# A change to a kernel

A Trainium2 kernel in Tile. Each change is traced through the code before it is run; then its result is given, and at the end why.

## The inputs

From the reference program:

~~~python
kernel_name = 'mk_adaln_ffn_d1_seqx_r4_f74301'
_drawn_inputs = setup_inputs
def setup_inputs(seed: int=0):
    np.random.seed(seed)
    _w = jnp.asarray
    def _rec_inputs():
        import jax
        import jax.numpy as jnp
        _rk = jax.random.key(seed)
        x = -1.394e-06 + 0.9999 * jax.random.normal(jax.random.fold_in(_rk, 1), (16, 256, 512), jnp.float32)
        _lenS = 256 - jax.random.randint(jax.random.fold_in(_rk, 7), (16,), 0, max(1, 256 // 4) + 1, jnp.int32)
        _lenS2 = 256 - jax.random.randint(jax.random.fold_in(_rk, 8), (16,), 0, max(1, 256 // 4) + 1, jnp.int32)
        cond_2048 = -0.00499425 + 1.0058 * jax.random.normal(jax.random.fold_in(_rk, 11), (16, 512), jnp.float32)
        return (x, cond_2048)
    x, cond_2048 = _rec_inputs()
    def _L0_cond_setup():
        import jax, jax.numpy as jnp
        import numpy as np
        B, T, D = (16, 128, 512)
        key = jax.random.key(seed)
        k0, k1, k2, k3 = jax.random.split(key, 4)
        scale = 1.0 / np.sqrt(D)
        return {'initial_state': jax.random.normal(k0, (B, D), jnp.float32), 'inputs': jax.random.normal(k1, (B, T, D), jnp.float32), 'W_ih': jax.random.normal(k2, (D, 3 * D), jnp.float32) * scale, 'W_hh': jax.random.normal(k3, (D, 3 * D), jnp.float32) * scale, 'b_ih': jnp.zeros((3 * D,), jnp.float32), 'b_hh': jnp.zeros((3 * D,), jnp.float32)}
    _L0_cond_all = _L0_cond_setup()
    _L0_cond_in = {k: v for k, v in _L0_cond_all.items() if k in ('W_ih', 'W_hh', 'b_ih', 'b_hh')}
    del _L0_cond_all
    def _L0_ffn_setup():
        import jax, jax.numpy as jnp
        import numpy as np
        IN_F, OUT_F = (512, 512)
        N_EXPERTS, RANK, TOP_K = (8, 128, 2)
        key = jax.random.key(seed)
        k_x, k_r, k_a, k_b = jax.random.split(key, 4)
        hidden_states = jax.random.normal(k_x, (4, 1024, IN_F), dtype=jnp.float32)
        router_w = jax.random.normal(k_r, (IN_F, N_EXPERTS), dtype=jnp.float32) * IN_F ** (-0.5)
        Wa = jax.random.normal(k_a, (N_EXPERTS, IN_F, RANK), dtype=jnp.float32) * IN_F ** (-0.5)
        Wb = jax.random.normal(k_b, (N_EXPERTS, RANK, OUT_F), dtype=jnp.float32) * RANK ** (-0.5)
        return {'hidden_states': hidden_states, 'router_w': router_w, 'Wa': Wa, 'Wb': Wb}
    _L0_ffn_all = _L0_ffn_setup()
    _L0_ffn_in = {k: v for k, v in _L0_ffn_all.items() if k in ('router_w', 'Wa', 'Wb')}
    del _L0_ffn_all
    return {'x': x, 'cond_2048': cond_2048, 'L0_cond_W_ih': _L0_cond_in['W_ih'], 'L0_cond_W_hh': _L0_cond_in['W_hh'], 'L0_cond_b_ih': _L0_cond_in['b_ih'], 'L0_cond_b_hh': _L0_cond_in['b_hh'], 'L0_ffn_router_w': _L0_ffn_in['router_w'], 'L0_ffn_Wa': _L0_ffn_in['Wa'], 'L0_ffn_Wb': _L0_ffn_in['Wb']}
def setup_inputs(seed=0):
    import zlib
    import numpy as np
    out = dict(_drawn_inputs(seed))
    spreads = {'L0_cond_b_ih': (0.0, 0.1), 'L0_cond_b_hh': (0.0, 0.1)}
    factors = {}
    for name, (base, spread) in spreads.items():
        noise = np.random.default_rng([zlib.crc32(name.encode()), seed]).standard_normal(out[name].shape)
        drawn = base * np.exp(spread * noise) if base else spread * noise
        out[name] = jnp.asarray(drawn.astype(out[name].dtype))
    for name, factor in factors.items():
        out[name] = (out[name] * factor).astype(out[name].dtype)
    return out
~~~

## The kernel

This version passes the check below. Lines that stand in the diff are not repeated here, as marked.

~~~python
from contextlib import ExitStack
import concourse.bass as bass
import concourse.tile as tile
from concourse import mybir
from concourse.masks import make_identity, make_upper_triangular
from concourse._compat import with_exitstack
FP = mybir.dt.float32
I32 = mybir.dt.int32
SYNC = mybir.DependencyInfo(
    mybir.DependencyClass.Sync, mybir.DependencyReason.DATA
)
AF = mybir.ActivationFunctionType
ALU = mybir.AluOpType
AX = mybir.AxisListType
PSUM = bass.MemoryType.PSUM
P = 128
TS = 8
# ... lines 18 to 23 stand in the diff
    tc: tile.TileContext,
    x: bass.AP,
    cond: bass.AP,
    w_ih: bass.AP,
    w_hh: bass.AP,
    b_ih: bass.AP,
    b_hh: bass.AP,
    router_w: bass.AP,
    wa: bass.AP,
    wb: bass.AP,
# ... lines 34 to 39 stand in the diff
    NQ = P // 32
    NB = T // TS
    NM = TS // 2
    G = 3 * D
    HE = E // 2
    const = ctx.enter_context(tc.tile_pool(name="const", bufs=1))
    xp = ctx.enter_context(tc.tile_pool(name="xp", bufs=3))
    xtp = ctx.enter_context(tc.tile_pool(name="xtp", bufs=3))
    stp = ctx.enter_context(tc.tile_pool(name="stp", bufs=3))
    rwp = ctx.enter_context(tc.tile_pool(name="rwp", bufs=2))
    chk = ctx.enter_context(tc.tile_pool(name="chk", bufs=2))
    slb = ctx.enter_context(tc.tile_pool(name="slb", bufs=3))
    dram = ctx.enter_context(
        tc.tile_pool(name="dram", bufs=2, space=bass.MemoryType.DRAM)
    )
    dramc = ctx.enter_context(
        tc.tile_pool(name="dramc", bufs=1, space=bass.MemoryType.DRAM)
    )
    moe = ctx.enter_context(tc.tile_pool(name="moe", bufs=2))
    ps_g = ctx.enter_context(tc.tile_pool(name="ps_g", bufs=1, space=PSUM))
    ps_b = ctx.enter_context(tc.tile_pool(name="ps_b", bufs=4, space=PSUM))
    ps_r = ctx.enter_context(tc.tile_pool(name="ps_r", bufs=1, space=PSUM))
    def big(name):
        return ps_b.tile([P, 512], FP, tag="big", name=name)
    xs = {}
    def load_x(i):
        xt = xp.tile([P, NM, P], FP, tag="x", name=f"x_{i}")
# ... lines 67 to 82 stand in the diff
    bhh = const.tile([P, 2, P], FP, name="bhh")
    for j in range(NJ):
# ... lines 85 to 175 stand in the diff
        gates.append(g)
# ... lines 177 to 193 stand in the diff
                lhsT=xts[m][:, q, :],
                rhs=wih[:, q, :].rearrange("p (g j d) -> p g j d", g=3, j=NJ)[
                    :, :, j, :
                ],
                start=False,
                stop=(q == NQ - 1),
                skip_group_check=True,
# ... lines 201 to 232 stand in the diff
            self.n_slabs = (2 * P * k + (P - 1) * E) // P
# ... lines 234 to 241 stand in the diff
            self.scatters, self.loads = [], []
        def ranks(self):
# ... lines 244 to 299 stand in the diff
            self.t8, self.first, self.sv = t8, first, sv
# ... lines 301 to 340 stand in the diff
                    in_offset=None,
                    bounds_check=SM * P - 1,
                    oob_is_err=False,
                ).ins
                key = f"scatter_{self.c}"
                if self.scatters:
                    tc.declare_no_dep(ins, group=key, reason="different slots")
                tc.add_to_no_dep_group(key, ins)
                for name in x_users[self.c % 2]:
                    tc.add_manual_dep(ins, name, SYNC, reason="slots")
                self.scatters.append(ins.name)
        def tables(self):
            k = self.k
            PE = [[] for _ in range(6)] + [[("ranks",)]]
            AFTER = [[] for _ in range(7)]
            AFTER[6] = [("places",), ("fetch", 0), ("fetch", 1)]
            AFTER.append([("experts",)] + [("scatter", 0), ("scatter", 1)])
            for n in range(2, k, 2):
                AFTER[-1] += [("fetch", m) for m in (n, n + 1) if m < k]
                AFTER.append([("scatter", m) for m in (n, n + 1) if m < k])
            PE += [[] for _ in range(len(AFTER) - len(PE))]
            self.PE, self.AFTER = PE, AFTER
    class Route:
        def __init__(self, i, hist, rows, chunk, k):
            self.i, self.hist, self.rows = i, hist, rows
            self.chunk, self.k = chunk, k
        def keep(self):
            hd = dram.tile([B, TS, D], FP, tag="H", bufs=14, name=f"H_{self.i}")
# ... lines 369 to 388 stand in the diff
                )
            self.rt = rt
# ... lines 391 to 416 stand in the diff
            [("fetch",), ("soft0",)],
            [],
            [("norm",)],
            [("soft1",)],
            [("soft2",)],
        ]
    class Slab:
        def __init__(self, chunk, n):
            self.chunk, self.n = chunk, n
            self.name = f"{chunk.c}_{n}"
        def load(self):
# ... lines 428 to 434 stand in the diff
                    ),
                ).ins
                for name in ch.scatters:
                    tc.add_manual_dep(ins, name, SYNC, reason="slots")
# ... lines 439 to 451 stand in the diff
                    in_offset=bass.IndirectOffsetOnAxis(
                        ap=ch.wrow[:, n : n + 1], axis=0
                    ),
                    bounds_check=E * P - 1,
                    oob_is_err=False,
# ... lines 457 to 463 stand in the diff
        def down(self):
            ps = big(f"at_ps_{self.name}")
# ... lines 466 to 484 stand in the diff
            self.ps = ps
# ... lines 486 to 506 stand in the diff
                    in_offset=bass.IndirectOffsetOnAxis(
                        ap=ix[:, self.k : self.k + 1], axis=0
                    ),
                    bounds_check=ch.n_slabs * P - 1,
                    oob_is_err=False,
                )
                self.y.append(y)
        def add(self, n):
# ... lines 515 to 528 stand in the diff
            self.ps = {}
        def prep(self):
# ... lines 531 to 555 stand in the diff
            self.rt = rt
# ... lines 557 to 565 stand in the diff
        def soft3(self):
            i = self.i
            mask = moe.tile([P, E], FP, tag="mask", name=f"mask_b{i}")
            self.cb = moe.tile([P, E], FP, tag="cb", name=f"cb_b{i}")
            top2(i, self.ex, self.sm, mask, self.cb)
            self.a = moe.tile([P, E, R], FP, tag="a", bufs=1, name=f"a_{i}")
            self.aT = moe.tile([P, E, P], FP, tag="aT", bufs=1, name=f"aT_{i}")
        def down(self, s, q):
            if q == 0:
# ... lines 575 to 581 stand in the diff
                        "p e r -> p (e r)"
                    ),
                    start=(q == 0),
                    stop=(q == NQ - 1),
# ... lines 586 to 592 stand in the diff
            )
# ... lines 594 to 605 stand in the diff
        def up(self, e):
            if e == 0:
# ... lines 608 to 614 stand in the diff
                    start=(e == 0),
                    stop=(e == E - 1),
                )
# ... lines 618 to 625 stand in the diff
            [("down", 0, 0), ("down", 0, 1)],
            [("down", 0, 2), ("down", 0, 3)],
            [("down", 1, 0), ("down", 1, 1)],
            [("down", 1, 2), ("down", 1, 3), ("trans", 0)],
            [("trans", 1), ("up", 0), ("up", 1)],
            [("up", 2), ("up", 3)],
            [("up", 4), ("up", 5)],
            [("up", 6), ("up", 7)],
        ]
        AFTER = [
            [("prep",)],
            [("soft1",)],
            [("soft2",)],
            [("soft3",)],
            [("scale", 0)],
            [("evict", 0), ("scale", 1)],
            [("evict", 1)],
            [],
            [],
            [("store",)],
        ]
    def h_in(hist, t):
        return hist[:, t, :, 0:32] if t % 2 == 0 else hist[:, t, :, 16:48]
    def step(i, t, hT, hrow, rows):
# ... lines 650 to 656 stand in the diff
                    lhsT=hT[:, q, :],
                    rhs=whh[:, q, :].rearrange("p (g j d) -> p g j d", g=3, j=NJ)[
                        :, :, j, :
                    ],
                    start=False,
                    stop=(q == NQ - 1),
# ... lines 663 to 705 stand in the diff
    starts = {}
    end = 0
    ends = []
    for k in CHUNKS:
        end += k * TS
        ends.append(end)
    ready = [e + LAG for e in ends]
    until = ready[1:] + [ready[-1] + TS * CHUNKS[-1]]
    slabs = [(2 * P * k + (P - 1) * E) // P for k in CHUNKS]
    def at_step(n, make):
        starts.setdefault(n, []).append(make)
    chunks = []
    for c, k in enumerate(CHUNKS):
        at_step(ends[c] - k * TS, lambda c=c, k=k: chunks.append(Chunk(c, k)))
        for n in range(slabs[c]):
            at_step(
                ready[c] + n * (until[c] - ready[c]) // slabs[c],
                lambda c=c, n=n: agents.append(Slab(chunks[c], n)),
# ... lines 724 to 730 stand in the diff
            )
    def advance(phase):
        for g in agents:
            if phase == 0:
                g.age = getattr(g, "age", -1) + 1
            for what, *args in (g.PE, g.AFTER)[phase][g.age]:
# ... lines 737 to 748 stand in the diff
            now += 1
            m = i * NM + t // 2
            hT = step(i, t, hT, hrow, rows)
            if m + 1 < T // 2:
                for q in (0, 1) if t % 2 == 0 else (2, 3):
                    gate_in(m + 1, q)
            advance(0)
            hrow = back(hT, f"h_{i}_{t}")
            advance(1)
            if t % 2 == 0:
# ... lines 759 to 764 stand in the diff
            agents.append(Route(i, hists[i % 3], rows, ch, k))
            if k == ch.k - 1:
                ch.tables()
                agents.append(ch)
        else:
            agents.append(Moe(i, hists[i % 3]))
    while agents or starts:
        for make in starts.pop(now, []):
            make()
        now += 1
        advance(0)
        advance(1)
_INS = [
    "x",
    "cond_2048",
    "L0_cond_W_ih",
    "L0_cond_W_hh",
    "L0_cond_b_ih",
    "L0_cond_b_hh",
    "L0_ffn_router_w",
    "L0_ffn_Wa",
    "L0_ffn_Wb",
]
_OUTS = [((16, 256, 512), "float32")]
def kernel(**inputs):
    import numpy as _np
    import concourse.bacc as _bacc
    import concourse.tile as _tile
    from concourse import mybir as _mybir
    from concourse.bass_utils import run_bass_kernel_spmd as _run
    nc = _bacc.Bacc("TRN2", target_bir_lowering=False, num_devices=1)
    arrays, args = {}, []
    for name in _INS:
        a = _np.ascontiguousarray(inputs[name])
        arrays[f"in_{name}_dram"] = a
        args.append(
            nc.dram_tensor(
                f"in_{name}_dram", a.shape, _mybir.dt.from_np(a.dtype), kind="ExternalInput"
            ).ap()
        )
    for i, (shape, dtype) in enumerate(_OUTS):
        dt = _mybir.dt.from_np(_np.dtype(dtype))
        args.append(nc.dram_tensor(f"out_{i}_dram", shape, dt, kind="ExternalOutput").ap())
    with _tile.TileContext(nc) as tc:
        gru_moe_kernel(tc, *args)
    r = _run(nc, [arrays], core_ids=[0])
    got = tuple(r.results[0][f"out_{i}_dram"] for i in range(len(_OUTS)))
    return got[0]
~~~

## The check

Each version is built for the chip and then run in the instruction-level simulator with its race detector on. The run must end, and the outputs must be finite and agree with the reference within bounds. A version can fail by a data race, a semaphore race, a deadlock, NaN or inf, wrong values, a read of memory that it has not written, or a refusal by the build. The simulator fills memory that was never written with NaN and refuses most reads of bytes that still belong to an earlier tile. Tile gives a tile its slot at its first write; tiles of one tag take their slots in the order in which the code first writes them, while other ready work may be reordered; a deadlock over slots is found when the kernel is built.

## Change 1, to the kernel above

~~~diff
--- before.py
+++ after.py
@@ -18,6 +18,14 @@
 NG = 3
 CHUNKS = [6, 9, 7, 4, 2]
 LAG = 11
+class Pinned:
+    def __init__(self, tc, engine):
+        self.tc, self.engine = tc, engine
+    def __getattr__(self, op):
+        call = getattr(self.engine, op)
+        def pinned(*args, **kwargs):
+            return self.tc.keep_in_program_order(call(*args, **kwargs))
+        return pinned
 @with_exitstack
 def gru_moe_kernel(
     ctx: ExitStack,
@@ -34,6 +42,8 @@
     out: bass.AP,
 ):
     nc = tc.nc
+    pe, dve, act = (Pinned(tc, e) for e in (nc.tensor, nc.vector, nc.scalar))
+    pool, sp = (Pinned(tc, e) for e in (nc.gpsimd, nc.sync))
     B, T, D = x.shape
     E, _, R = wa.shape
     NJ = D // P
@@ -67,16 +77,16 @@
         for j in range(NJ):
             for s in range(2):
                 p0 = 32 * j + 16 * s
-                nc.sync.dma_start(
+                sp.dma_start(
                     xt[p0 : p0 + B],
                     x[:, i * TS + s : (i + 1) * TS : 2, j * P : (j + 1) * P],
                 )
         xs[i] = xt
     load_x(0)
     h0 = const.tile([P, P], FP, name="h0")
-    nc.vector.memset(h0, 0.0)
+    dve.memset(h0, 0.0)
     for j in range(NJ):
-        nc.scalar.dma_start(
+        act.dma_start(
             h0[32 * j + 16 : 32 * j + 32, :], cond[:, j * P : (j + 1) * P]
         )
     bias = const.tile([P, 4, P], FP, name="bias")
@@ -85,91 +95,90 @@
         q32 = slice(32 * j, 32 * j + 32)
         bi = b_ih.rearrange("(g j d) -> j g d", g=3, j=NJ)[j]
         bh = b_hh.rearrange("(g j d) -> j g d", g=3, j=NJ)[j]
-        nc.scalar.dma_start(bias[q32, 1:4, :], bi[None].broadcast_to([32, 3, P]))
-        nc.scalar.dma_start(bhh[q32], bh[None, 0:2].broadcast_to([32, 2, P]))
-        nc.scalar.dma_start(bias[q32, 0:1, :], bh[None, 2:3].broadcast_to([32, 1, P]))
-    nc.vector.tensor_add(bias[:, 1:3, :], bias[:, 1:3, :], bhh)
+        act.dma_start(bias[q32, 1:4, :], bi[None].broadcast_to([32, 3, P]))
+        act.dma_start(bhh[q32], bh[None, 0:2].broadcast_to([32, 2, P]))
+        act.dma_start(bias[q32, 0:1, :], bh[None, 2:3].broadcast_to([32, 1, P]))
     wih = const.tile([P, NQ, G], FP, name="wih")
     for j in range(NJ):
-        nc.sync.dma_start(
+        sp.dma_start(
             wih[32 * j : 32 * j + 32, :, :],
             w_ih[j * P : (j + 1) * P, :].rearrange("(q c) n -> c q n", c=32),
         )
     whh = const.tile([P, NQ, G], FP, name="whh")
     for j in range(NJ):
         src = w_hh[j * P : (j + 1) * P, :].rearrange("(q c) n -> c q n", c=32)
-        nc.sync.dma_start(whh[32 * j : 32 * j + 32, :, D:G], src[:, :, 0 : 2 * D])
-        nc.sync.dma_start(whh[32 * j : 32 * j + 32, :, 0:D], src[:, :, 2 * D : G])
+        sp.dma_start(whh[32 * j : 32 * j + 32, :, D:G], src[:, :, 0 : 2 * D])
+        sp.dma_start(whh[32 * j : 32 * j + 32, :, 0:D], src[:, :, 2 * D : G])
     load_x(1)
     wr_sb = const.tile([P, NQ, E], FP, name="wr_sb")
     wa_sb = const.tile([P, NQ, E, R], FP, name="wa_sb")
     for j in range(NJ):
-        nc.sync.dma_start(
+        sp.dma_start(
             wr_sb[32 * j : 32 * j + 32, :, :],
             router_w[j * P : (j + 1) * P, :].rearrange("(q c) e -> c q e", c=32),
         )
         for q in range(NQ):
             d0 = j * P + q * 32
-            nc.sync.dma_start(
+            sp.dma_start(
                 wa_sb[32 * j : 32 * j + 32, q, :, :],
                 wa[:, d0 : d0 + 32, :].rearrange("e c r -> c e r"),
             )
     wb_sb = const.tile([P, E, D], FP, name="wb_sb")
-    nc.sync.dma_start(wb_sb, wb.rearrange("e r f -> r e f"))
+    sp.dma_start(wb_sb, wb.rearrange("e r f -> r e f"))
     wa_rows = dramc.tile([E * P, NQ * R], FP, name="wa_rows")
     for e in range(E):
-        nc.sync.dma_start(
+        sp.dma_start(
             wa_rows[e * P : (e + 1) * P, :].rearrange("p (q r) -> p q r", q=NQ),
             wa_sb[:, :, e, :],
         )
     wb_rows = wb.rearrange("e r f -> (e r) f")
     zero = const.tile([P, 512], FP, name="zero")
-    nc.gpsimd.memset(zero, 0.0)
+    pool.memset(zero, 0.0)
     ones = const.tile([P, 1], FP, name="ones")
-    nc.gpsimd.memset(ones, 1.0)
+    pool.memset(ones, 1.0)
     half = const.tile([P, 1], FP, name="half")
-    nc.gpsimd.memset(half, 0.5)
+    pool.memset(half, 0.5)
     ident = const.tile([P, P], FP, name="ident")
     make_identity(nc, ident)
     upper = const.tile([P, P], FP, name="upper")
     make_upper_triangular(nc, upper, val=1.0, diag=False)
     ones_sq = const.tile([P, P], FP, name="ones_sq")
-    nc.gpsimd.memset(ones_sq, 1.0)
+    pool.memset(ones_sq, 1.0)
     KM = max(CHUNKS)
     SM = max((2 * P * k + (P - 1) * E) // P for k in CHUNKS)
     pages = const.tile([P, KM], FP, name="pages")
     for k in range(KM):
-        nc.gpsimd.memset(pages[:, k : k + 1], float(P * k))
+        pool.memset(pages[:, k : k + 1], float(P * k))
     count = const.tile([P, SM], FP, name="count")
     for k in range(SM):
-        nc.gpsimd.memset(count[:, k : k + 1], float(k))
+        pool.memset(count[:, k : k + 1], float(k))
     before = const.tile([P, E, E], FP, name="before")
-    nc.gpsimd.memset(before, 0.0)
+    pool.memset(before, 0.0)
     for e in range(1, E):
-        nc.gpsimd.memset(before[:, e, 0:e], 1.0)
+        pool.memset(before[:, e, 0:e], 1.0)
     x_slots, x_users = [], []
     for n in range(2):
         xd = dramc.tile([SM * P, D], FP, name=f"x_slots_{n}")
-        fill = nc.sync.dma_start(
+        fill = sp.dma_start(
             xd.rearrange("(p k) f -> p k f", p=P),
             zero[:, None, :].broadcast_to([P, SM, D]),
         ).ins
         x_slots.append(xd)
         x_users.append([fill.name])
     pidx_i = const.tile([P, 1], I32, name="pidx_i")
-    nc.gpsimd.iota(pidx_i, pattern=[[0, 1]], base=0, channel_multiplier=1)
+    pool.iota(pidx_i, pattern=[[0, 1]], base=0, channel_multiplier=1)
     pidx = const.tile([P, 1], FP, name="pidx")
-    nc.gpsimd.tensor_copy(pidx, pidx_i)
+    pool.tensor_copy(pidx, pidx_i)
     hists = []
     for n in range(3):
         hist = const.tile([P, TS, NQ, 48], FP, name=f"hist_{n}")
-        nc.gpsimd.memset(hist, 0.0)
+        pool.memset(hist, 0.0)
         hists.append(hist)
     gates = []
     for n in range(NG):
         g = ps_g.tile([P, 512], FP, name=f"g_{n}")
         for j in range(NJ):
-            nc.tensor.matmul(
+            pe.matmul(
                 g[32 * j : 32 * j + 32, :], lhsT=zero[:, 0:32], rhs=zero,
                 start=True, stop=True,
             )
@@ -177,17 +186,17 @@
     xts = {}
     def seed(m):
         if m < T // 2:
-            nc.scalar.copy(gates[m % NG], bias.rearrange("p g d -> p (g d)"))
+            act.copy(gates[m % NG], bias.rearrange("p g d -> p (g d)"))
     def trans_x(m):
         if m < T // 2:
             xt = xtp.tile([P, NQ, 32], FP, tag="xT", name=f"xT_{m}")
-            nc.vector.transpose(
+            dve.transpose(
                 xt.rearrange("p q c -> p (q c)"), xs[m // NM][:, m % NM, :]
             )
             xts[m] = xt
     def gate_in(m, q):
         for j in range(NJ):
-            nc.tensor.matmul(
+            pe.matmul(
                 gates[m % NG][32 * j : 32 * j + 32, P:512].rearrange(
                     "p (g d) -> p g d", g=3
                 ),
@@ -201,32 +210,32 @@
             )
     def softmax(i, lg, nrm):
         rn = moe.tile([P, 1], FP, tag="rn", name=f"rn_{i}")
-        nc.vector.tensor_scalar_max(rn, nrm, 1e-12)
-        nc.vector.reciprocal(rn, rn)
+        dve.tensor_scalar_max(rn, nrm, 1e-12)
+        dve.reciprocal(rn, rn)
         ls = moe.tile([P, E], FP, tag="ls", name=f"ls_{i}")
-        nc.vector.tensor_scalar_mul(ls, lg[:, 0:E], rn)
+        dve.tensor_scalar_mul(ls, lg[:, 0:E], rn)
         mx = moe.tile([P, 1], FP, tag="mx", name=f"mx_{i}")
-        nc.vector.reduce_max(mx, ls, axis=AX.X)
-        nc.vector.tensor_scalar_mul(mx, mx, -1.0)
+        dve.reduce_max(mx, ls, axis=AX.X)
+        dve.tensor_scalar_mul(mx, mx, -1.0)
         ex = moe.tile([P, E], FP, tag="ex", name=f"ex_{i}")
         sm = moe.tile([P, 1], FP, tag="sm", name=f"sm_{i}")
-        nc.scalar.activation(ex, ls, AF.Exp, bias=mx, accum_out=sm)
+        act.activation(ex, ls, AF.Exp, bias=mx, accum_out=sm)
         return ex, sm
     def top2(i, ex, sm, mask, cb):
         pr = moe.tile([P, 14], FP, tag="pr", name=f"pr_{i}")
-        nc.gpsimd.memset(pr[:, E:14], 2.0)
+        pool.memset(pr[:, E:14], 2.0)
         rs = moe.tile([P, 1], FP, tag="rs", name=f"rs_{i}")
-        nc.vector.reciprocal(rs, sm)
-        nc.vector.tensor_scalar_mul(pr[:, 0:E], ex, rs)
+        dve.reciprocal(rs, sm)
+        dve.tensor_scalar_mul(pr[:, 0:E], ex, rs)
         m8 = moe.tile([P, 8], FP, tag="m8", name=f"m8_{i}")
-        nc.vector.max(m8, pr)
+        dve.max(m8, pr)
         rp = moe.tile([P, 14], FP, tag="rp", name=f"rp_{i}")
-        nc.vector.match_replace(rp, m8, pr, -1.0)
+        dve.match_replace(rp, m8, pr, -1.0)
         s2 = moe.tile([P, 1], FP, tag="s2", name=f"s2_{i}")
-        nc.vector.tensor_add(s2, m8[:, 6:7], m8[:, 7:8])
-        nc.vector.reciprocal(s2, s2)
-        nc.vector.tensor_scalar(mask, rp[:, 0:E], 0.0, None, ALU.is_lt)
-        nc.vector.scalar_tensor_tensor(cb, pr[:, 0:E], s2, mask, ALU.mult, ALU.mult)
+        dve.tensor_add(s2, m8[:, 6:7], m8[:, 7:8])
+        dve.reciprocal(s2, s2)
+        dve.tensor_scalar(mask, rp[:, 0:E], 0.0, None, ALU.is_lt)
+        dve.scalar_tensor_tensor(cb, pr[:, 0:E], s2, mask, ALU.mult, ALU.mult)
     class Chunk:
         def __init__(self, c, k):
             self.c, self.k = c, k
@@ -234,8 +243,8 @@
             self.mask = chk.tile([P, KM + 1, E], FP, tag="mask", name=f"mask_{c}")
             self.pre = chk.tile([P, KM + 1, E], FP, tag="pre", name=f"pre_{c}")
             self.cb = chk.tile([P, KM, E], FP, tag="cb", name=f"cb_{c}")
-            nc.gpsimd.memset(self.pre[:, 0, :], 0.0)
-            nc.gpsimd.memset(self.mask[:, k, :], 0.0)
+            pool.memset(self.pre[:, 0, :], 0.0)
+            pool.memset(self.mask[:, k, :], 0.0)
             self.x = x_slots[c % 2]
             self.y = dramc.tile([self.n_slabs * P, D], FP, name=f"y_slots_{c}")
             self.rows = []
@@ -244,56 +253,56 @@
             c, k = self.c, self.k
             ps = ps_r.tile([P, 512], FP, tag="rt", name=f"rank_{c}")
             n = k * E
-            nc.tensor.matmul(
+            pe.matmul(
                 ps[:, 0 : n + E], lhsT=ones_sq,
                 rhs=self.pre[:, 0 : k + 1, :].rearrange("p k e -> p (k e)"),
                 start=True, stop=False,
             )
-            nc.tensor.matmul(
+            pe.matmul(
                 ps[:, 0 : n + E], lhsT=upper,
                 rhs=self.mask[:, 0 : k + 1, :].rearrange("p k e -> p (k e)"),
                 start=False, stop=True,
             )
             self.rank = chk.tile([P, KM + 1, E], FP, tag="rank", name=f"rk_{c}")
-            nc.vector.tensor_copy(
+            dve.tensor_copy(
                 self.rank[:, 0 : k + 1, :].rearrange("p k e -> p (k e)"),
                 ps[:, 0 : n + E],
             )
         def places(self):
             c, k, S = self.c, self.k, self.n_slabs
             full = chk.tile([P, E, KM], FP, tag="full", name=f"full_{c}")
-            nc.vector.tensor_tensor(
+            dve.tensor_tensor(
                 full[:, :, 0:k],
                 self.rank[:, k, :, None].broadcast_to([P, E, k]),
                 pages[:, None, 0:k].broadcast_to([P, E, k]),
                 ALU.is_gt,
             )
             t8 = chk.tile([P, E], FP, tag="t8", name=f"t8_{c}")
-            nc.vector.reduce_sum(t8, full[:, :, 0:k], axis=AX.X)
+            dve.reduce_sum(t8, full[:, :, 0:k], axis=AX.X)
             tri = chk.tile([P, E, E], FP, tag="tri", name=f"tri_{c}")
-            nc.vector.tensor_tensor(
+            dve.tensor_tensor(
                 tri, before, t8[:, None, :].broadcast_to([P, E, E]), ALU.mult
             )
             first = chk.tile([P, E], FP, tag="first", name=f"first_{c}")
-            nc.vector.reduce_sum(first, tri, axis=AX.X)
+            dve.reduce_sum(first, tri, axis=AX.X)
             slot = chk.tile([P, KM, E], FP, tag="slot", name=f"slot_{c}")
             sv = slot[:, 0:k, :]
-            nc.vector.scalar_tensor_tensor(
+            dve.scalar_tensor_tensor(
                 sv, first[:, None, :].broadcast_to([P, k, E]), float(P),
                 self.rank[:, 0:k, :], ALU.mult, ALU.add,
             )
-            nc.vector.scalar_tensor_tensor(
+            dve.scalar_tensor_tensor(
                 sv, sv, 1.0, self.mask[:, 0:k, :], ALU.add, ALU.mult
             )
             self.hi = chk.tile([P, KM], FP, tag="hi", name=f"hi_{c}")
-            nc.vector.reduce_max(self.hi[:, 0:k], sv, axis=AX.X)
+            dve.reduce_max(self.hi[:, 0:k], sv, axis=AX.X)
             lo = chk.tile([P, KM], FP, tag="lo", name=f"lo_{c}")
-            nc.vector.reduce_sum(lo[:, 0:k], sv, axis=AX.X)
-            nc.vector.tensor_sub(lo[:, 0:k], lo[:, 0:k], self.hi[:, 0:k])
+            dve.reduce_sum(lo[:, 0:k], sv, axis=AX.X)
+            dve.tensor_sub(lo[:, 0:k], lo[:, 0:k], self.hi[:, 0:k])
             self.idx = []
             for v, what in ((self.hi, "ihi"), (lo, "ilo")):
                 ix = chk.tile([P, KM], I32, tag=what, name=f"{what}_{c}")
-                nc.vector.tensor_scalar(
+                dve.tensor_scalar(
                     ix[:, 0:k], v[:, 0:k], -1.0, 0.0, ALU.add, ALU.max
                 )
                 self.idx.append(ix)
@@ -301,40 +310,40 @@
         def experts(self):
             c, k, S = self.c, self.k, self.n_slabs
             end = chk.tile([P, E], FP, tag="end", name=f"end_{c}")
-            nc.vector.tensor_add(end, self.first, self.t8)
+            dve.tensor_add(end, self.first, self.t8)
             past = chk.tile([P, SM, E - 1], FP, tag="past", name=f"past_{c}")
-            nc.vector.tensor_tensor(
+            dve.tensor_tensor(
                 past[:, 0:S, :],
                 end[:, None, 0 : E - 1].broadcast_to([P, S, E - 1]),
                 count[:, 0:S, None].broadcast_to([P, S, E - 1]),
                 ALU.is_le,
             )
             ef = chk.tile([P, SM], FP, tag="ef", name=f"ef_{c}")
-            nc.vector.reduce_sum(ef[:, 0:S], past[:, 0:S, :], axis=AX.X)
+            dve.reduce_sum(ef[:, 0:S], past[:, 0:S, :], axis=AX.X)
             self.wrow = chk.tile([P, SM], I32, tag="wrow", name=f"wrow_{c}")
-            nc.vector.tensor_scalar(
+            dve.tensor_scalar(
                 self.wrow[:, 0:S], ef[:, 0:S], float(P), pidx, ALU.mult, ALU.add
             )
             eq = chk.tile([P, KM, E], FP, tag="eq", name=f"eq_{c}")
-            nc.vector.tensor_tensor(
+            dve.tensor_tensor(
                 eq[:, 0:k, :], self.sv,
                 self.hi[:, 0:k, None].broadcast_to([P, k, E]), ALU.is_equal,
             )
-            nc.vector.tensor_mul(eq[:, 0:k, :], eq[:, 0:k, :], self.cb[:, 0:k, :])
+            dve.tensor_mul(eq[:, 0:k, :], eq[:, 0:k, :], self.cb[:, 0:k, :])
             whi = chk.tile([P, KM], FP, tag="whi", name=f"whi_{c}")
-            nc.vector.reduce_sum(whi[:, 0:k], eq[:, 0:k, :], axis=AX.X)
+            dve.reduce_sum(whi[:, 0:k], eq[:, 0:k, :], axis=AX.X)
             wlo = chk.tile([P, KM], FP, tag="wlo", name=f"wlo_{c}")
-            nc.vector.reduce_sum(wlo[:, 0:k], self.cb[:, 0:k, :], axis=AX.X)
-            nc.vector.tensor_sub(wlo[:, 0:k], wlo[:, 0:k], whi[:, 0:k])
+            dve.reduce_sum(wlo[:, 0:k], self.cb[:, 0:k, :], axis=AX.X)
+            dve.tensor_sub(wlo[:, 0:k], wlo[:, 0:k], whi[:, 0:k])
             self.w = [whi, wlo]
         def fetch(self, k):
             ht = moe.tile([P, D], FP, tag="ht2", bufs=2, name=f"ht2_{self.c}_{k}")
-            nc.sync.dma_start(ht, self.rows[k].rearrange("b t d -> (b t) d"))
+            sp.dma_start(ht, self.rows[k].rearrange("b t d -> (b t) d"))
             self.ht = getattr(self, "ht", {})
             self.ht[k] = ht
         def scatter(self, k):
             for ix in self.idx:
-                ins = nc.gpsimd.indirect_dma_start(
+                ins = pool.indirect_dma_start(
                     out=self.x[:, :],
                     out_offset=bass.IndirectOffsetOnAxis(ap=ix[:, k : k + 1], axis=0),
                     in_=self.ht[k][:, :],
@@ -369,20 +378,20 @@
             for j in range(NJ):
                 for s in range(2):
                     p0 = 32 * j + 16 * s
-                    nc.sync.dma_start(
+                    sp.dma_start(
                         hd[:, s:TS:2, j * P : (j + 1) * P],
                         self.rows[p0 : p0 + B, s:TS:2, :],
                     )
             self.chunk.rows.append(hd)
         def fetch(self):
             self.ht = moe.tile([P, D], FP, tag="ht", name=f"ht_{self.i}")
-            nc.sync.dma_start(
+            sp.dma_start(
                 self.ht, self.chunk.rows[self.k].rearrange("b t d -> (b t) d")
             )
         def logits(self):
             rt = ps_r.tile([P, 512], FP, tag="rt", name=f"rt_{self.i}")
             for q in range(NQ):
-                nc.tensor.matmul(
+                pe.matmul(
                     rt[:, 0:E],
                     lhsT=self.hc[:, q, :], rhs=wr_sb[:, q, :],
                     start=(q == 0), stop=(q == NQ - 1),
@@ -391,26 +400,26 @@
         def gather(self):
             self.hc = moe.tile([P, NQ, P], FP, tag="hc", name=f"hc_{self.i}")
             for q in range(NQ):
-                nc.gpsimd.tensor_copy(
+                pool.tensor_copy(
                     self.hc[:, q, :].rearrange("p (b t) -> p b t", t=TS),
                     self.hist[:, :, q, 16:32].rearrange("p t b -> p b t"),
                 )
         def soft0(self):
             self.lg = moe.tile([P, E], FP, tag="lgs", name=f"lg_{self.i}")
-            nc.vector.tensor_copy(self.lg, self.rt[:, 0:E])
+            dve.tensor_copy(self.lg, self.rt[:, 0:E])
         def norm(self):
             i = self.i
             junk = moe.tile([P, D], FP, tag="junk", bufs=1, name=f"junk_{i}")
             ss = moe.tile([P, 1], FP, tag="ss", name=f"ss_{i}")
-            nc.scalar.activation(junk, self.ht, AF.Square, accum_out=ss)
+            act.activation(junk, self.ht, AF.Square, accum_out=ss)
             self.nrm = moe.tile([P, 1], FP, tag="nrm", name=f"nrm_{i}")
-            nc.gpsimd.tensor_tensor(self.nrm, ss, half, ALU.pow)
+            pool.tensor_tensor(self.nrm, ss, half, ALU.pow)
         def soft1(self):
             self.ex, self.sm = softmax(self.i, self.lg, self.nrm)
         def soft2(self):
             ch, k = self.chunk, self.k
             top2(self.i, self.ex, self.sm, ch.mask[:, k, :], ch.cb[:, k, :])
-            nc.gpsimd.tensor_add(ch.pre[:, k + 1, :], ch.pre[:, k, :], ch.mask[:, k, :])
+            pool.tensor_add(ch.pre[:, k + 1, :], ch.pre[:, k, :], ch.mask[:, k, :])
         PE = [[], [("logits",)], [], [], [], []]
         AFTER = [
             [("keep",), ("gather",)],
@@ -428,7 +437,7 @@
             n, ch = self.n, self.chunk
             self.xg = slb.tile([P, P // 32, P], FP, tag="xg", name=f"xg_{self.name}")
             for j in range(NJ):
-                ins = nc.sync.dma_start(
+                ins = sp.dma_start(
                     self.xg[32 * j : 32 * j + 32],
                     ch.x[n * P : (n + 1) * P, j * P : (j + 1) * P].rearrange(
                         "(g s) d -> s g d", s=32
@@ -439,13 +448,15 @@
                 ch.loads.append(ins.name)
             if n == ch.n_slabs - 1:
                 x_users[ch.c % 2] = ch.loads
+        def weights(self):
+            n, ch = self.n, self.chunk
             self.wa = slb.tile([P, NQ, R], FP, tag="wag", name=f"wag_{self.name}")
             self.wb = slb.tile([P, D], FP, tag="wbg", name=f"wbg_{self.name}")
             for dst, src in (
                 (self.wa.rearrange("p q r -> p (q r)"), wa_rows[:, :]),
                 (self.wb[:, :], wb_rows),
             ):
-                nc.gpsimd.indirect_dma_start(
+                pool.indirect_dma_start(
                     out=dst,
                     out_offset=None,
                     in_=src,
@@ -457,7 +468,7 @@
                 )
         def turn(self):
             self.xt = slb.tile([P, NQ, P], FP, tag="xgT", bufs=2, name=f"xgT_{self.name}")
-            nc.vector.transpose(
+            dve.transpose(
                 self.xt.rearrange("p q (g s) -> p g q s", s=32),
                 self.xg.rearrange("p g (q c) -> p g q c", c=32),
             )
@@ -466,19 +477,19 @@
             for q in range(NQ):
                 for c in range(NJ):
                     c32 = slice(32 * c, 32 * c + 32)
-                    nc.tensor.matmul(
+                    pe.matmul(
                         ps[c32, 0:P], lhsT=self.wa[:, q, c32], rhs=self.xt[:, q, :],
                         start=(q == 0), stop=(q == NQ - 1),
                     )
             self.ps = ps
         def mid(self):
             self.at = slb.tile([P, P], FP, tag="at", bufs=2, name=f"at_{self.name}")
-            nc.scalar.copy(self.at, self.ps[:, 0:P])
+            act.copy(self.at, self.ps[:, 0:P])
         def up(self):
             ps = big(f"y_ps_{self.name}")
             for c in range(NJ):
                 c32 = slice(32 * c, 32 * c + 32)
-                nc.tensor.matmul(
+                pe.matmul(
                     ps[c32, :], lhsT=self.at[:, c32], rhs=self.wb,
                     start=True, stop=True,
                 )
@@ -486,21 +497,21 @@
         def store(self):
             n = self.n
             y = slb.tile([P, D], FP, tag="y", bufs=2, name=f"y_{self.name}")
-            nc.scalar.copy(y, self.ps)
-            nc.sync.dma_start(self.chunk.y[n * P : (n + 1) * P, :], y)
-        PE = [[], [], [], [("down",)], [("up",)]]
-        AFTER = [[("load",)], [], [("turn",)], [("mid",)], [("store",)]]
+            act.copy(y, self.ps)
+            sp.dma_start(self.chunk.y[n * P : (n + 1) * P, :], y)
+        PE = [[], [], [], [], [("down",)], [("up",)]]
+        AFTER = [[("load",)], [], [("weights",)], [("turn",)], [("mid",)], [("store",)]]
     class Combine:
         def __init__(self, i, chunk, k):
             self.i, self.chunk, self.k = i, chunk, k
         def load(self):
             i, ch = self.i, self.chunk
             self.xr = moe.tile([P, D], FP, tag="xr", name=f"xr_{i}")
-            nc.sync.dma_start(self.xr, x[:, i * TS : (i + 1) * TS, :])
+            sp.dma_start(self.xr, x[:, i * TS : (i + 1) * TS, :])
             self.y = []
             for n, ix in enumerate(ch.idx):
                 y = slb.tile([P, D], FP, tag=f"yg{n}", bufs=2, name=f"yg_{i}_{n}")
-                nc.gpsimd.indirect_dma_start(
+                pool.indirect_dma_start(
                     out=y[:, :],
                     out_offset=None,
                     in_=ch.y[:, :],
@@ -515,14 +526,14 @@
             i, k = self.i, self.k
             if n == 0:
                 self.o = moe.tile([P, D], FP, tag="o", name=f"o_{i}")
-            nc.vector.scalar_tensor_tensor(
+            dve.scalar_tensor_tensor(
                 self.o, self.y[n], self.chunk.w[n][:, k : k + 1],
                 self.o if n else self.xr, ALU.mult, ALU.add,
             )
             if n:
-                nc.sync.dma_start(out[:, i * TS : (i + 1) * TS, :], self.o)
-        PE = [[], [], [], []]
-        AFTER = [[("load",)], [], [("add", 0)], [("add", 1)]]
+                sp.dma_start(out[:, i * TS : (i + 1) * TS, :], self.o)
+        PE = [[], [], [], [], []]
+        AFTER = [[("load",)], [], [], [("add", 0)], [("add", 1)]]
     class Moe:
         def __init__(self, i, hist):
             self.i, self.hist = i, hist
@@ -531,25 +542,25 @@
             i = self.i
             hc = moe.tile([P, NQ, P], FP, tag="hc", name=f"hc_{i}")
             for q in range(NQ):
-                nc.gpsimd.tensor_copy(
+                pool.tensor_copy(
                     hc[:, q, :].rearrange("p (b t) -> p b t", t=TS),
                     self.hist[:, :, q, 16:32].rearrange("p t b -> p b t"),
                 )
             sq = moe.tile([P, NQ, P], FP, tag="sq", bufs=1, name=f"sq_{i}")
-            nc.gpsimd.tensor_mul(sq, hc, hc)
+            pool.tensor_mul(sq, hc, hc)
             self.hc, self.sq = hc, sq
             self.xr = moe.tile([P, D], FP, tag="xr", name=f"xr_{i}")
-            nc.sync.dma_start(self.xr, x[:, i * TS : (i + 1) * TS, :])
+            sp.dma_start(self.xr, x[:, i * TS : (i + 1) * TS, :])
         def route(self):
             i = self.i
             rt = ps_r.tile([P, 512], FP, tag="rt", name=f"rt_{i}")
             for q in range(NQ):
-                nc.tensor.matmul(
+                pe.matmul(
                     rt[:, 0:E], lhsT=self.hc[:, q, :], rhs=wr_sb[:, q, :],
                     start=(q == 0), stop=(q == NQ - 1),
                 )
             for q in range(NQ):
-                nc.tensor.matmul(
+                pe.matmul(
                     rt[:, E : E + 1], lhsT=self.sq[:, q, :], rhs=ones,
                     start=(q == 0), stop=(q == NQ - 1),
                 )
@@ -557,9 +568,9 @@
         def soft1(self):
             i = self.i
             lg = moe.tile([P, E + 1], FP, tag="lg", name=f"lg_{i}")
-            nc.vector.tensor_copy(lg, self.rt[:, 0 : E + 1])
+            dve.tensor_copy(lg, self.rt[:, 0 : E + 1])
             nrm = moe.tile([P, 1], FP, tag="nrm", name=f"nrm_{i}")
-            nc.gpsimd.tensor_tensor(nrm, lg[:, E : E + 1], half, ALU.pow)
+            pool.tensor_tensor(nrm, lg[:, E : E + 1], half, ALU.pow)
             self.lg, self.nrm = lg, nrm
         def soft2(self):
             self.ex, self.sm = softmax(self.i, self.lg, self.nrm)
@@ -575,7 +586,7 @@
                 self.ps["a", s] = big(f"a_ps_{self.i}_{s}")
             for c in range(NJ):
                 c32 = slice(32 * c, 32 * c + 32)
-                nc.tensor.matmul(
+                pe.matmul(
                     self.ps["a", s][c32, :],
                     lhsT=self.hc[:, q, c32],
                     rhs=wa_sb[:, q, s * HE : (s + 1) * HE, :].rearrange(
@@ -586,7 +597,7 @@
                 )
         def scale(self, s):
             e4 = slice(s * HE, (s + 1) * HE)
-            nc.vector.tensor_mul(
+            dve.tensor_mul(
                 self.a[:, e4, :],
                 self.ps.pop(("a", s)).rearrange("p (e r) -> p e r", e=HE),
                 self.cb[:, e4, None].broadcast_to([P, HE, R]),
@@ -594,12 +605,12 @@
         def trans(self, s):
             ps = big(f"aT_ps_{self.i}_{s}")
             for k in range(HE):
-                nc.tensor.transpose(
+                pe.transpose(
                     ps[:, k * P : (k + 1) * P], self.a[:, s * HE + k, :], ident
                 )
             self.ps["t", s] = ps
         def evict(self, s):
-            nc.scalar.copy(
+            act.copy(
                 self.aT[:, s * HE : (s + 1) * HE, :].rearrange("p e t -> p (e t)"),
                 self.ps.pop(("t", s)),
             )
@@ -608,7 +619,7 @@
                 self.ps["o"] = big(f"o_ps_{self.i}")
             for c in range(NJ):
                 c32 = slice(32 * c, 32 * c + 32)
-                nc.tensor.matmul(
+                pe.matmul(
                     self.ps["o"][c32, :],
                     lhsT=self.aT[:, e, c32],
                     rhs=wb_sb[:, e, :],
@@ -618,8 +629,8 @@
         def store(self):
             i = self.i
             o = moe.tile([P, D], FP, tag="o", name=f"o_{i}")
-            nc.vector.tensor_add(o, self.ps.pop("o"), self.xr)
-            nc.sync.dma_start(out[:, i * TS : (i + 1) * TS, :], o)
+            dve.tensor_add(o, self.ps.pop("o"), self.xr)
+            sp.dma_start(out[:, i * TS : (i + 1) * TS, :], o)
         PE = [
             [],
             [("route",)],
@@ -650,7 +661,7 @@
         g = gates[(i * NM + t // 2) % NG]
         for q in range(NQ):
             for j in range(NJ):
-                nc.tensor.matmul(
+                pe.matmul(
                     g[32 * j : 32 * j + 32, 0 : 3 * P].rearrange(
                         "p (g d) -> p g d", g=3
                     ),
@@ -663,43 +674,44 @@
                     skip_group_check=True,
                 )
         rz = stp.tile([P, 2 * P], FP, tag="rz", name=f"rz_{i}_{t}")
-        nc.scalar.activation(rz, g[:, P : 3 * P], AF.Tanh, scale=0.5)
+        act.activation(rz, g[:, P : 3 * P], AF.Tanh, scale=0.5)
         n = stp.tile([P, P], FP, tag="n", name=f"n_{i}_{t}")
-        nc.vector.scalar_tensor_tensor(
+        dve.scalar_tensor_tensor(
             n, rz[:, 0:P], 1.0, g[:, 0:P], ALU.add, ALU.mult
         )
-        nc.vector.scalar_tensor_tensor(
+        dve.scalar_tensor_tensor(
             n, n, 0.5, g[:, 3 * P : 4 * P], ALU.mult, ALU.add
         )
-        nc.scalar.activation(n, n, AF.Tanh)
+        act.activation(n, n, AF.Tanh)
         zh = stp.tile([P, P], FP, tag="zh", name=f"zh_{i}_{t}")
-        nc.vector.scalar_tensor_tensor(
+        dve.scalar_tensor_tensor(
             zh, rz[:, P : 2 * P], 1.0, hrow, ALU.add, ALU.mult
         )
         zc = stp.tile([P, P], FP, tag="zc", name=f"zc_{i}_{t}")
-        nc.vector.tensor_scalar(zc, rz[:, P : 2 * P], -0.5, 0.5, ALU.mult, ALU.add)
-        nc.vector.tensor_mul(n, n, zc)
+        dve.tensor_scalar(zc, rz[:, P : 2 * P], -0.5, 0.5, ALU.mult, ALU.add)
+        dve.tensor_mul(n, n, zc)
         hn = rows[:, t, :]
-        nc.vector.scalar_tensor_tensor(hn, zh, 0.5, n, ALU.mult, ALU.add)
+        dve.scalar_tensor_tensor(hn, zh, 0.5, n, ALU.mult, ALU.add)
         hist = hists[i % 3]
         lo = 16 if t % 2 == 0 else 0
-        nc.vector.transpose(
+        dve.transpose(
             hist[:, t, :, lo : lo + 32], hn.rearrange("p (q c) -> p q c", q=NQ)
         )
         return h_in(hist, t)
     def back(hT, name):
         hrow = stp.tile([P, P], FP, tag="h", name=name)
-        nc.vector.transpose(hrow.rearrange("p (q c) -> p q c", q=NQ), hT)
+        dve.transpose(hrow.rearrange("p (q c) -> p q c", q=NQ), hT)
         return hrow
     h0T = const.tile([P, NQ, 48], FP, name="h0T")
-    nc.gpsimd.memset(h0T, 0.0)
-    nc.vector.transpose(h0T[:, :, 0:32], h0.rearrange("p (q c) -> p q c", q=NQ))
+    pool.memset(h0T, 0.0)
+    dve.transpose(h0T[:, :, 0:32], h0.rearrange("p (q c) -> p q c", q=NQ))
     hT = h0T[:, :, 16:48]
     hrow = back(hT, "h_first")
+    trans_x(0)
+    trans_x(1)
+    dve.tensor_add(bias[:, 1:3, :], bias[:, 1:3, :], bhh)
     seed(0)
     seed(1)
-    trans_x(0)
-    trans_x(1)
     for q in range(NQ):
         gate_in(0, q)
     agents = []
@@ -724,7 +736,7 @@
             )
         for n in range(k):
             at_step(
-                until[c] + len(Slab.PE) + n,
+                until[c] + len(Slab.PE) + 2 * n,
                 lambda c=c, k=k, n=n: agents.append(
                     Combine(ends[c] // TS - k + n, chunks[c], n)
                 ),
@@ -737,12 +749,17 @@
                 getattr(g, what)(*args)
         if phase == 1:
             agents[:] = [g for g in agents if g.age + 1 < len(g.PE)]
+    def new_rows(i):
+        rows = rwp.tile([P, TS, P], FP, tag="rows", name=f"rows_{i}")
+        dve.memset(rows[0:1, 0, 0:1], 0.0)
+        return rows
     n_sparse = sum(CHUNKS)
     now = 0
+    rows_next = new_rows(0)
     for i in range(NB):
         if i + 2 < NB:
             load_x(i + 2)
-        rows = rwp.tile([P, TS, P], FP, tag="rows", name=f"rows_{i}")
+        rows, rows_next = rows_next, None
         for t in range(TS):
             for make in starts.pop(now, []):
                 make()
@@ -759,6 +776,8 @@
                 trans_x(m + 2)
             else:
                 seed(m + 2)
+            if t == TS - 2:
+                rows_next = new_rows(i + 1)
         if i < n_sparse:
             ch = chunks[-1]
             k = i - (ends[ch.c] // TS - ch.k)
~~~

### Trace

1. The hunks in order.
 - `Pinned` wraps each engine and passes every call through `tc.keep_in_program_order`; `pe, dve, act, pool, sp` replace `nc.*`.
 - Setup, gates, softmax, top2, Chunk, Route: the same instructions on the wrappers.
 - Slab: the weight gathers move from `load` to `weights`; the schedule grows from 5 to 6 ages. Tags xg, wag, wbg (bufs 3); xgT, at, y (bufs 2).
 - Combine: the schedule grows from 4 to 5 ages, with adds at ages 3 and 4. Tags xr, o, yg0, yg1.
 - Moe and step: wrappers only. The bias add moves below `trans_x(0)`, `trans_x(1)`.
 - Combine starts go from `until[c] + len(Slab.PE) + n` to `+ 2 * n`.
 - `new_rows` writes one element of the next rows tile at `t == TS - 2`.

2. Do chained uses of the wrapper still work? `ins = pool.indirect_dma_start(...).ins` needs `keep_in_program_order` to return its argument. The wrapper is written on that basis, and its body is not printed. Its name and use fix its effect: one engine's wrapped instructions keep the order of the code. What was free to move earlier no longer is.

3. Moved bias add: does a seed read the bias too early? `dve.tensor_add(bias[:, 1:3, :], ...)` stands before `seed(0)`, which is the first reader through `act.copy(gates[m % NG], bias...)`. The tracked dependency holds. Closed.

4. rows, bufs 2. rows_{i+1} is first written at t=6 of block i and needs the slot of rows_{i-1}. The DMAs of `keep` for block i-1 are emitted at step 8i (age 0), and the last write of rows_{i-1} is in block i-1. All precede it in the code. At i=31 the extra rows_32 is only memset. Closed.

5. Timetable: ends = 48, 120, 176, 208, 224; ready = 59, 131, 187, 219, 235; until = 131, 187, 219, 235, 251; slabs = 2k+7 = 19, 25, 21, 15, 11. Slab starts never share a step; chunk 3 starts one at each step 219..233.

6. Slab tags under pinning, at one slab per step. xg is written at age 0 and read by `turn` at age 3; the agents list runs older agents first, so turn of n-3 precedes load of n: three live, bufs 3. wbg is written at age 2 and read at PE age 5, in the earlier phase: three live. wag: two. xgT and at: written after one age, read in PE of the next, within 2. Closed.

7. PSUM tag big, bufs 4. A slab pair holds at_ps and y_ps in one step. Moe holds a0 and a1 at age 4, a1 and t0 at age 5, t1 and o at age 6. The maximum is 2+2=4. Closed.

8. yg0 and yg1, bufs 2, Combines two steps apart. At step s the Combine of s-4 runs `("add", 1)` and, being older, precedes the load at s. Two live. Closed by agent order.

9. xr, bufs 2, shared by Combine and Moe. Moe 28 holds xr over steps 232..241. The Combine of step 233 finds Moe 28 and the Combine of 231 live, so `sp.dma_start(self.xr, ...)` waits for add 0 at step 234. Does that add need an sp instruction behind the waiting one? Its own loads were issued at 231; the slab turned at 234 was loaded at 231. No cycle appears here, only a stall.

10. chk tags, bufs 2, against the slower Combines. The index tiles are `ix = chk.tile([P, KM], I32, tag=what, ...)` with what = "ihi" and "ilo", first written by dve in `places` (`AFTER[6]`), and last read by the gathers in `Combine.load`, `for n, ix in enumerate(ch.idx)`.
 - Chunk 2: places at 176+6=182. The Combines of chunk 0 load at 137, ..., 147. Free.
 - Chunk 3: places at 214. The Combines of chunk 1 load at 193, ..., 209, and their adds end at 213, before experts at 215. Free.
 - Chunk 4: it is appended after block 27, so age 0 is step 224 and places falls at step 230. The Combines of chunk 2 load at 225+2n for n=0..6: 225, 227, 229, 231, 233, 235, 237. Four of the seven load after step 230.

11. Is there a slot for ihi_4 at step 230? Slots are held by ihi_2 and ihi_3. ihi_3 was written at 214 and is read by the Combines of 241..247. ihi_2 is read by gathers at 231..237. So the dve `tensor_scalar` that writes ihi_4 must wait for the pool gather of step 237.

12. Can the pool gathers reach step 237 with dve held there? The gather at 231 first writes a yg0 tile; its two slots are held by the Combines of 227 and 229. The slot of 227 is released by its `dve.scalar_tensor_tensor(self.o, self.y[n], ...)`, add 0 at age 3, step 230. Chunk 4 (appended at 224) precedes the Combine of 227 in `agents`, so `places` comes before that add in dve's code order. Pinned, the add stands behind the ihi_4 write. Were it ahead of it, the gather of 235 would still need the adds of the Combine of 231, at steps 234 and 235, all behind.

13. The cycle: dve write of ihi_4 waits for the pool gather of 237; that gather, in pool order, stands behind the gather of 231; that one waits for yg0 of 227; its release is a dve instruction behind the ihi_4 write. Neither engine may overtake. In the kernel before the change the adds were free to move ahead of the write, so the same overlap of tiles formed no loop.

14. Does another line give ihi a third slot? `chk = ctx.enter_context(tc.tile_pool(name="chk", bufs=2))`, and the tile call has no bufs of its own. The same holds for ilo. Whether the index gathers are pinned is also printed: `pool.indirect_dma_start(`.

15. Weighing: ordering, spaces and operands raise nothing else in the printed lines. The cycle over ihi between dve and pool follows from code order and slot counts alone, on every schedule, and is found when slots are assigned at build. Forecast: a deadlock at step 230, chunk 4's `places`.

Verdict before the run: it deadlocks (chance of passing: 6 in 100).

### Result

The version deadlocked.

~~~text
DeadlockException: Deadlock detected!
Tile yg_18_0_15367 (needed by I-15370, InstDMACopy from kernel.py::27) is waiting for a slot of tag 'yg0' of pool 'slb' (bufs=2); all of that tag's slots are held by yg_16_0_14924, yg_17_0_15129.
Tile yg_18_1_15371 (needed by I-15374, InstDMACopy from kernel.py::27) is waiting for a slot of tag 'yg1' of pool 'slb' (bufs=2); all of that tag's slots are held by yg_16_1_14928, yg_17_1_15133.
Tile ihi_4_15225 (needed by I-15226, InstTensorScalarPtr from kernel.py::27) is waiting for a slot of tag 'ihi' of pool 'chk' (bufs=2); all of that tag's slots are held by ihi_2_11196, ihi_3_13799.
Tile wag_3_11_15460 (needed by I-15464, InstDMACopy from kernel.py::27) is waiting for a slot of tag 'wag' of pool 'slb' (bufs=3); all of that tag's slots are held by wag_3_10_15357, wag_3_8_15119, wag_3_9_15242.
Tile xg_3_11_15250 (needed by I-15251, InstDMACopy from kernel.py::27) is waiting for a slot of tag 'xg' of pool 'slb' (bufs=3); all of that tag's slots are held by xg_3_10_15137, xg_3_8_14932, xg_3_9_15027.
Tile wbg_3_11_15461 (needed by I-15467, InstDMACopy from kernel.py::27) is waiting for a slot of tag 'wbg' of pool 'slb' (bufs=3); all of that tag's slots are held by wbg_3_10_15358, wbg_3_8_15120, wbg_3_9_15243.
If the tiles on a line above must be live at the same time, raise bufs= for their tag or give some of them another tag.
  line 827, in kernel: with _tile.TileContext(nc) as tc:
~~~

## Trying a fix

Steps 10 to 13 found it: `ihi_4` waits while `ihi_2` and `ihi_3` fill bufs=2, and `yg_18` waits behind `yg_16`, `yg_17`. Index tiles of three chunks overlap, so `ihi` and `ilo` need three slots; so do `whi` and `wlo`, written at 231, read until 241.

~~~diff
--- before.py
+++ after.py
@@ -302,5 +302,5 @@
             self.idx = []
             for v, what in ((self.hi, "ihi"), (lo, "ilo")):
-                ix = chk.tile([P, KM], I32, tag=what, name=f"{what}_{c}")
+                ix = chk.tile([P, KM], I32, tag=what, bufs=3, name=f"{what}_{c}")
                 dve.tensor_scalar(
                     ix[:, 0:k], v[:, 0:k], -1.0, 0.0, ALU.add, ALU.max
@@ -331,7 +331,7 @@
             )
             dve.tensor_mul(eq[:, 0:k, :], eq[:, 0:k, :], self.cb[:, 0:k, :])
-            whi = chk.tile([P, KM], FP, tag="whi", name=f"whi_{c}")
+            whi = chk.tile([P, KM], FP, tag="whi", bufs=3, name=f"whi_{c}")
             dve.reduce_sum(whi[:, 0:k], eq[:, 0:k, :], axis=AX.X)
-            wlo = chk.tile([P, KM], FP, tag="wlo", name=f"wlo_{c}")
+            wlo = chk.tile([P, KM], FP, tag="wlo", bufs=3, name=f"wlo_{c}")
             dve.reduce_sum(wlo[:, 0:k], self.cb[:, 0:k, :], axis=AX.X)
             dve.tensor_sub(wlo[:, 0:k], wlo[:, 0:k], whi[:, 0:k])
~~~

With three slots, chunk 4 writes its indices and weights beside those of chunks 2 and 3, and the adds behind them can run. Four more tiles of 36 bytes per partition, before padding, are a small load. `wrow_2` is last read about step 219, before `wrow_4` at 231. The tags `xr` and `o` stall after 232 but wait only on earlier or independent work. The left-over risk is a hidden second loop late in the run. Chance of passing: 86 in 100.

The patched version passed the check.

The run confirms that three slots per tag let the build finish and the check pass; the patched version was not run on a chip. The patch cures the fault for the check and keeps the pinning and the later Combines. It gives up only a little space in `chk`. The `whi` and `wlo` hunks were not run without the `ihi` and `ilo` one, so the run does not prove them by themselves.

## Why change 1 failed

The rule comes from the code and the message: instructions issued through `Pinned` stay in code order, and a new tile waits until a slot of its tag is released. So a write that waits for a slot must not hold back, on its own engine or through other waits, work that the release depends on. To stand in code order ahead of such work on another engine is only a stall while that work can still run, as with the `xr` load of step 9. Before the change, adds could be issued ahead of a waiting write, and Combines started one step apart, so fewer gathers were left behind it.

On a chip. The build stops while the instructions are being ordered, so no program exists and nothing reaches a chip.

The trace in hindsight. The forecast before the run was right. Steps 10 to 13 decided it.

Step 13, "the same overlap of tiles formed no loop": the overlap was smaller. The old starts were 219+5+n, that is 224 to 230, so one gather of chunk 2 came after `places` in code order, against four now.

Step 15, "raise nothing else in the printed lines": `whi` and `wlo` also lack a slot. Chunk 4's `experts` at 231 stands on dve ahead of chunk 2's adds up to 241. This loop was not run by itself; the patched version has `bufs=3` there.

Step 2 rested on the unprinted body of `keep_in_program_order`; the result fits its reading.

To carry over. When a change pins engines to program order, or delays consumers where engines are pinned, check for each tag whether the write that reuses a slot holds back, on its own engine or through waits on other engines and tags, an instruction that the slot's release depends on. After one such tag is found, check the sibling tags with the same lifetime.
